# A change to a kernel

A Trainium2 kernel in raw Bass. Each change is traced through the code before it is run; then its result is given, and at the end why.

## The inputs

From the reference program:

~~~python
kernel_name = 'mk_gnn_resnorm_d2_gnn_r8_6b7390'
~~~

The reference program's inputs, by name, type and shape:

~~~text
x: float32 [1250, 512]
src: int32 [21250]
dst: int32 [21250]
edge_weight: float32 [21250]
node_vec1: float32 [1250, 1]
L0_gnn_f_w1: float32 [64, 16]
L0_gnn_f_b1: float32 [16]
L0_gnn_f_w2: float32 [16, 16]
L0_gnn_f_b2: float32 [16]
L0_gnn_s1_w: float32 [4, 16, 512]
L0_gnn_s1_b: float32 [4, 512]
L0_gnn_b1_w: float32 [4, 16, 512]
L0_gnn_b1_b: float32 [4, 512]
L0_gnn_wq: float32 [4, 512, 512]
L0_gnn_bq: float32 [4, 512]
L0_gnn_wk: float32 [4, 512, 512]
L0_gnn_bk: float32 [4, 512]
L0_gnn_wv: float32 [4, 512, 512]
L0_gnn_bv: float32 [4, 512]
L0_gnn_wo: float32 [4, 512, 512]
L0_gnn_bo: float32 [4, 512]
L0_gnn_s2_w: float32 [4, 16, 512]
L0_gnn_s2_b: float32 [4, 512]
L0_gnn_b2_w: float32 [4, 16, 512]
L0_gnn_b2_b: float32 [4, 512]
L0_gnn_m_w1: float32 [4, 512, 512]
L0_gnn_m_b1: float32 [4, 512]
L0_gnn_m_w2: float32 [4, 512, 512]
L0_gnn_m_b2: float32 [4, 512]
L1_gnn_weight: float32 [512, 512]
~~~

## The kernel

This version passes the check below. Parts that the changes do not touch are left out, as marked.

~~~python
from contextlib import ExitStack
import concourse.bass as bass
from concourse import mybir
ALU = mybir.AluOpType
ACT = mybir.ActivationFunctionType
AX = mybir.AxisListType
F32 = mybir.dt.float32
F32R = mybir.dt.float32r
BF16 = mybir.dt.bfloat16
F16 = mybir.dt.float16
I32 = mybir.dt.int32
P = 128
N = 1250
NT = -(-N // P)
NP = NT * P
LAST = N - (NT - 1) * P
D = 512
KT = D // P
H = 4
DH = D // H
LAYERS = 4
C16 = 16
FREQS = 32
EPS = 1e-5
SCALE = float(DH) ** -0.5
ABSENT = -1e30
E = 21250
GK = 3
GE = GK * P
NG = -(-E // GE)
WIN = 32
CHUNK_G = 4
NCH = NG // CHUNK_G
SBUFS = 4
AHEAD = SBUFS - 1
UNROLL_G = 2 * CHUNK_G
# ... lines 37 to 39 left out
GROUPS = NT // 2
PAIR = 2 * P
SLOTS = 6
STACK = SLOTS * C16 + 3
S1, S2, B1, B2, BV, BO, MB2 = range(7)
KINDS, CKINDS = 7, 4
BIAS_ROWS = 3 * LAYERS * KT
BIG = 3.0e38
# ... lines 48 to 53 stand in the diff
PI_IN = 3.1415925
WT_ROUNDS = ((0, 4), (4, 8), (8, NT))
ROUNDS = (
    [(0, d) for d in (0, 1, 2, 3)],
    [(0, d) for d in (4, 5, 6, 7)],
    [(0, 8), (0, 9), (1, 8), (1, 9)],
    [(1, d) for d in (0, 1, 2, 3)],
# ... lines 61 to 71 stand in the diff
    wo_ready=H * NT, x_added=H * NT,
    bn_done=2 * NT, centered=2 * NT, inverted=H * NT, var_eps=2 * NT, h_ready=2 * GROUPS, h_relu=2 * GROUPS, h_split=2 * GROUPS,
    m2_ready=NT, x_mlp=NT,
    piece_hi=4 * H + 2 * KT, piece_split=4 * H + 2 * KT, pads_zero=3,
    bias_cur=1,
)
def build(nc, T, out):
    ctx = ExitStack()
    with ctx:
        def sb(name, shape, dt, c=ctx):
            return c.enter_context(nc.sbuf_tensor(name, shape, dt))
# ... lines 83 to 88 stand in the diff
        cstack = sb("cstack", [STACK, NP], BF16)
        stacks = sb("stacks_sb", [STACK, KINDS, D], BF16)
        bias_all = sb("bias_all", [P, 3, LAYERS, KT], F32)
# ... lines 92 to 105 left out
        fcol_i = sb("fcol_i", [64, 1], I32)
        oT_hi = sb("oT_hi", [P, PAIR], F32R)
# ... lines 108 to 120 stand in the diff
            with ExitStack() as late:
                cpart = [sb(f"cpart{i}", [C16, NP], BF16, late) for i in range(3)]
            sin_a = sb("sin_a", [64, NP], F32, prep)
            sin_b = sb("sin_b", [64, NP], F32, prep)
            hcond = sb("hcond", [33, NP], F32, prep)
# ... lines 126 to 139 stand in the diff
            y2 = sb("y2", [P, 2, D], F32, mlp)
            mw_hi = [sb("mw1_hi", [P, KT, D], F32R, mlp)]
            mw_lo = [sb("mw1_lo", [P, KT, D], F32R, mlp)]
        with ExitStack() as fin:
# ... lines 144 to 189 stand in the diff
            return ps[:, b * 512 + lo:b * 512 + hi]
        S = {name: sem(name) for name in PER}
        piece_in = [sem(f"piece_in{i}") for i in range(2)]
        stacks1_in, stacks2_in = sem("stacks1_in"), sem("stacks2_in")
        noise_in, f_in, bias_in, x_in, edge_in = (sem(n) for n in ("noise_in", "f_in", "bias_in", "x_in", "edge_in"))
        pre_set, rows_in, row_parts, stack_out, stack_zero = (sem(n) for n in ("pre_set", "rows_in", "row_parts", "stack_out", "stack_zero"))
        rchain, dchain, sin_ready, emb_ready, hraw, hexp, hsilu = (sem(n) for n in ("rchain", "dchain", "sin_ready", "emb_ready", "hraw", "hexp", "hsilu"))
        cond_raw, cond_hi, cond_parts, cstack_in, iota_set = (sem(n) for n in ("cond_raw", "cond_hi", "cond_parts", "cstack_in", "iota_set"))
        table_zero, edges_ready, edges_turned, eplan = (sem(n) for n in ("table_zero", "edges_ready", "edges_turned", "eplan"))
        flag_read = sem("flag_read")
        a_dist, a_onehot = sem("a_dist"), sem("a_onehot")
        e_win, e_parts, e_onehot, e_sum, e_added, e_chain = (sem(n) for n in ("e_win", "e_parts", "e_onehot", "e_sum", "e_added", "e_chain"))
# ... lines 202 to 207 stand in the diff
        pool_passed, dve_passed, act_passed = sem("pool_passed"), sem("dve_passed"), sem("act_passed")
        z_ready, z_hi_done, z_split, pad_zero = (sem(n) for n in ("z_ready", "z_hi_done", "z_split", "pad_zero"))
        wt_in = [sem(f"wt_in{i}") for i in range(3)]
        wt_turned, wt_hi_done, wt_split, agg_ready, agg_added, res_ready = (sem(n) for n in ("wt_turned", "wt_hi_done", "wt_split", "agg_ready", "agg_added", "res_ready"))
        stored = [sem(f"stored{i}") for i in range(2)]
# ... lines 213 to 225 stand in the diff
            return slice(c * PAIR, (c + 1) * PAIR)
        NCHUNKS = ((0, 512), (512, 1024), (1024, NP))
        def round_view(PT, n, r):
# ... lines 229 to 232 left out
            j, d = ROUNDS[r][0]
# ... lines 234 to 253 stand in the diff
            sp.dma_start(out[j * P:j * P + n, :], res[0:n, j % 2, :]).then_inc(stored[j % 2], 16)
        block = ctx.enter_context(nc.Block())
        @block.sync
        def _(sp):
            for s in counted:
                sp.sem_inc(s, START)
            sp.wait_ge(pre_set, 1)
            sp.dma_start(sin_a[:, 0:N], T["node_vec1"].rearrange("n o -> o n").broadcast_to([64, N])).then_inc(noise_in, 16)
# ... lines 262 to 290 left out
            for i, part in enumerate(WEIGHT_PART):
                for k in range(CKINDS):
                    sp.dma_start(w_stack[i, :, k].rearrange("j l d -> j (l d)"),
                                 row_part[part][KINDS + k * C16:KINDS + (k + 1) * C16, :]).then_inc(stack_out, 16)
            for part in range(3):
                sp.dma_start(b_stack[part].rearrange("k l d -> k (l d)"), row_part[part][0:KINDS, :]).then_inc(stack_out, 16)
            sp.wait_ge(tables_done, 1)
            sp.dma_start(w_dram.rearrange("t p n -> p t n"), CW[:, 1]).then_inc(w_stored, 16)
# ... lines 299 to 304 stand in the diff
                                 w_stack[:, :, w, bass.ds(l, 1), :].rearrange("i j k o d -> (i j) k (o d)")).then_inc(loaded, 16)
                    sp.dma_start(stacks[SLOTS * C16:STACK, b, :],
# ... lines 307 to 340 stand in the diff
                    sp.wait_ge(wt_turned, 3 * (j - 2))
                sp.dma_start(prob[:, j % 3, 0:N], w_dram[j]).then_inc(wt_in[j % 3], 16)
# ... lines 343 to 349 left out
        def _(pool):
# ... lines 351 to 391 left out
            with pool.Fori(0, LAYERS) as l:
                def wait(name, n):
                    pool.wait_ge(S[name], START + l * PER[name] + n)
# ... lines 395 to 403 left out
                def rest(n):
                    wait("piece_hi", n + 1)
                    raw, hi, lo = piece_parts(n)
                    pool.tensor_tensor(lo, raw, hi.bitcast(F32), ALU.subtract).then_inc(S["piece_split"], 1)
# ... lines 408 to 412 left out
                def h_rest(c, half_):
                    wait("h_relu", 2 * c + half_ + 1)
                    pool.tensor_tensor(hT_lo[:, c % 2, 2 * half_:2 * half_ + 2, :], h32[:, half_],
                                       hT_hi[:, c % 2, 2 * half_:2 * half_ + 2, :].bitcast(F32), ALU.subtract)\
                        .then_inc(S["h_split"], 1)
# ... lines 418 to 428 stand in the diff
                    pool.memset(prob[:, b, N:NP], 0.0).then_inc(S["pads_zero"], 1)
                norm(0)
                norm(1)
                for h in range(H):
# ... lines 433 to 443 left out
                    if h < H - 1:
# ... lines 445 to 451 stand in the diff
                    h_rest(c, 0)
# ... lines 453 to 459 stand in the diff
                rsqrt(3 * NT - 2)
            pool.wait_ge(S["m2_ready"], START + LAYERS * NT)
            pool.memset(prob[:, :, N:NP], 0.0).then_inc(pad_zero, 1)
# ... lines 463 to 469 left out
        def _(act):
# ... lines 471 to 495 left out
            for t in range(NT):
# ... lines 497 to 500 left out
                if t >= 2:
# ... lines 502 to 507 stand in the diff
                def y_hi_(n):
                    t = n % NT
                    wait("y_turned", n + 1)
                    act.activation(yT_hi[:, :, nt(t)], bank(5 + n % 2).rearrange("p (k c) -> p k c", k=KT),
                                   ACT.Copy).then_inc(S["y_hi"], 1)
                def qk_hi_(h, c):
                    wait("qk_ready", GROUPS * h + c + 1)
                    b = qk_bank(h, c)
# ... lines 516 to 530 stand in the diff
                    if r == 0:
                        wait("o_ready", GROUPS * h + g)
                    o, i = round_view(PT_hi, n, r)
                    act.activation(o, i, ACT.Copy).then_inc(S["pt_hi"], 1)
                def o_hi_(h, g):
                    wait("o_ready", GROUPS * h + g + 1)
                    wait("wo_ready", NT * h + 2 * g)
                    act.activation(oT_hi[:], bank(7, 0, PAIR), ACT.Copy).then_inc(S["o_hi"], 1)
                def relu(c, half_):
# ... lines 540 to 545 left out
                    for i in range(2):
                        t = 2 * half_ + i
                        for o in (h32[:, half_, i, :], hT_hi[:, c % 2, t, :]):
# ... lines 549 to 582 stand in the diff
                        i = NT * h + 2 * g + 2
# ... lines 584 to 586 left out
                        for r in range(5):
                            pt_hi_(h, g, r)
                            if last and more:
# ... lines 590 to 609 stand in the diff
                        y_hi_(NT + 2 * c + 2)
                    relu(c, 1)
                    if c < GROUPS - 1:
# ... lines 613 to 619 stand in the diff
            for t in range(NT):
                act.wait_ge(x1_turned, t + 1)
                act.activation(yT_hi[:, :, nt(t)], bank(5 + t % 2).rearrange("p (k c) -> p k c", k=KT), ACT.Copy)\
                   .then_inc(x1_hi, 1)
                if t:
                    act.wait_ge(z_ready, t)
                    act.activation(z_hi[:, t - 1, :], bank(3 + (t - 1) % 2), ACT.Copy).then_inc(z_hi_done, 1)
# ... lines 627 to 637 left out
        def _(dve):
# ... lines 639 to 702 left out
            def window(c, first):
                off = eT[:, 1, :, first].rearrange("p b g -> p g b")
# ... lines 705 to 750 left out
            with dve.Else():
                with dve.Fori(0, NT) as s:
                    with dve.Fori(0, NG) as g:
                        for b in range(GK):
# ... lines 755 to 766 left out
                            for k in range(2):
                                dst = CW[:, k, bass.ds(s, 1), :].rearrange("p o n -> p (o n)")
# ... lines 769 to 771 left out
            def absences(t):
                if t >= 2:
                    dve.wait_ge(mask_done, t - 1)
                dve.tensor_scalar(absent[:, t % 2, :], CW[:, 0, t, :], 0.0, ABSENT, ALU.is_equal, ALU.mult).then_inc(mask_in, 1)
            dve.wait_ge(x_in, 32)
            absences(0)
            for t in range(NT):
                if t + 1 < NT:
                    absences(t + 1)
                if t < NT - 1:
# ... lines 782 to 788 stand in the diff
                    dve.bn_aggr(mv[:, t, :], bn[:, t % 2, :]).then_inc(S["stats_ready"], 1)
            dve.wait_ge(mask_done, NT)
            with dve.Fori(0, LAYERS) as l:
                def wait(name, n):
                    dve.wait_ge(S[name], START + l * PER[name] + n)
# ... lines 794 to 825 left out
                def y_lo_(n):
                    wait("y_hi", n + 1)
                    dve.tensor_tensor(yT_lo[:, :, nt(n % NT)], bank(5 + n % 2).rearrange("p (k c) -> p k c", k=KT),
                                      yT_hi[:, :, nt(n % NT)].bitcast(F32), ALU.subtract).then_inc(S["y_split"], 1)
                def qk_lo_(h, c):
                    wait("qk_hi", GROUPS * h + c + 1)
                    b = qk_bank(h, c)
                    for i, (hi, lo) in enumerate(((q_hi, q_lo), (k_hi, k_lo))):
                        m = dve.scalar_tensor_tensor(out=lo[:, pair(c)], in0=bank(b, i * PAIR, (i + 1) * PAIR),
# ... lines 835 to 852 stand in the diff
                    wait("exped", i + 1)
# ... lines 854 to 862 left out
                    dve.tensor_tensor(lo, i, hi.bitcast(F32), ALU.subtract).then_inc(S["pt_split"], 1)
# ... lines 864 to 872 left out
                def add_mlp(t):
                    wait("m2_ready", t + 1)
                    dve.tensor_tensor(x[:, t, :], bank(4 + 3 * (t % 2)), x[:, t, :], ALU.add).then_inc(S["x_mlp"], 1)
                for t in range(2):
# ... lines 877 to 900 stand in the diff
                        i = NT * h + 2 * g + 2
# ... lines 902 to 904 left out
                        for r in range(5):
                            pt_lo_(h, g, r)
                            if r == 0 and last and not more:
# ... lines 908 to 915 stand in the diff
                                add_wo(h, 2 * g - 2 + r // 2)
# ... lines 917 to 929 left out
                    if h < H - 1:
                        mask(NT * (h + 1))
# ... lines 932 to 938 stand in the diff
                add_wo(H - 1, NT - 2)
# ... lines 940 to 1027 left out
        def _(pe):
            def mm(o, a, b, start, stop):
                return pe.matmul(o, a, b, start=start, stop=stop)
            def mm3(o, a_hi, a_lo, b_hi, b_lo, start, stop):
                mm(o, a_hi, b_hi, start, False)
                mm(o, a_hi, b_lo, False, False)
                return mm(o, a_lo, b_hi, False, stop)
# ... lines 1035 to 1074 left out
            with pe.Else():
                with pe.Fori(0, NT) as s:
                    with pe.Fori(0, NG) as g:
                        for b in range(GK):
                            step = s * NG * GK + g * GK + b
                            pe.wait_ge(g_onehot, step + 1)
                            pe.wait_ge(g_chain, START + 3 * step)
                            for lo, hi in ((0, 512), (512, 1024), (1024, N)):
                                mm(ps[:, lo:hi], oh_src[:], oh_dst[:, 0, lo:hi], True, True)
                                for part in range(3):
                                    m = mm(ps[:, 1536 + lo:1536 + hi], oh_src[:], oh_dst[:, 1 + part, lo:hi],
                                           part == 0, part == 2)
                            m.then_inc(g_sum, 1)
# ... lines 1088 to 1094 stand in the diff
                    wait(*m_last[0])
                    m_last[0] = (name, n)
# ... lines 1097 to 1112 left out
                def turn_y(n):
# ... lines 1114 to 1118 left out
                    if n in (NT, NT + 1):
                        wait("pt_split", PER["pt_split"] - 1 + n - NT)
                    else:
                        wait("y_split", max(n - 1, 0))
                    y = y1[:, n % 3, :] if n < NT else y2[:, n % 2, :]
# ... lines 1124 to 1163 stand in the diff
                        if b in (0, 2, 3):
                            wait("masked", i if b == 2 else max(i - 1, 0))
                        lo, hi = max(b * 512, (i % 2) * N), min((b + 1) * 512, (i % 2 + 1) * N)
                        off = (i % 2) * N
# ... lines 1168 to 1176 left out
                def turn(h, g, r):
# ... lines 1178 to 1180 left out
                    if n < 2:
# ... lines 1182 to 1202 stand in the diff
                    t = 2 * g + j
                    take_m("x_added", NT * h + t + 1)
# ... lines 1205 to 1211 stand in the diff
                    mm3(bank(7), oT_hi[:, cols], oT_lo[:, cols], wo_hi[:], wo_lo[:], h > 0, True).then_inc(S["wo_ready"], 1)
                def hidden(c, half_):
                    n = 2 * c + half_
                    if c:
                        wait("h_relu", n - 1)
# ... lines 1217 to 1223 stand in the diff
                            m = mm3(bank(2 + half_, i * PAIR, (i + 1) * PAIR), mw_hi[0][:, k, nt(t)], mw_lo[0][:, k, nt(t)],
                                    yT_hi[:, k, pair(c)], yT_lo[:, k, pair(c)], k == 0, k == KT - 1)
                    m.then_inc(S["h_ready"], 1)
                def mlp_out(t):
# ... lines 1228 to 1230 left out
                    elif t:
                        wait("x_mlp", t - 1)
# ... lines 1233 to 1239 stand in the diff
                        m = mm3(o, hT_hi[:, c % 2, k, nt(j)], hT_lo[:, c % 2, k, nt(j)], mw_hi[1][:, k, :], mw_lo[1][:, k, :],
                                False, k == KT - 1)
                    m.then_inc(S["m2_ready"], 1)
                pe.wait_ge(stacks1_in, l * 16 * 2 + 16 * 2)
                cond(0)
# ... lines 1245 to 1263 stand in the diff
                        t = 2 * g + 2
                        if g:
                            out_heads(h, g - 1)
                        for r in range(5):
# ... lines 1268 to 1272 left out
                            elif last:
                                if r == 0:
                                    cond(NT)
                                if r == 4:
# ... lines 1277 to 1284 stand in the diff
                    if more:
                        wait("qk_split", GROUPS * (h + 2))
                        scores_a(h + 1, 0, 0)
                        scores_a(h + 1, 0, 1)
# ... lines 1289 to 1295 stand in the diff
                project(H - 1, GROUPS - 1, 0)
# ... lines 1297 to 1367 left out
def kernel(**inputs):
# ... lines 1369 to 1374 left out
    T = {name: nc.dram_tensor(f"in_{name}_dram", a.shape, _mybir.dt.from_np(a.dtype), kind="ExternalInput").ap()
# ... lines 1376 to 1380 left out
~~~

## The check

Each version is built for the chip and then run in the instruction-level simulator with its race detector on. The run must end, and the outputs must be finite and agree with the reference within bounds. A version can fail by a data race, a semaphore race, a deadlock, NaN or inf, wrong values, a read of memory that it has not written, or a refusal by the build. The simulator fills memory that was never written with NaN and refuses most reads of bytes that still belong to an earlier tile. The race detector takes semaphore waits and drains, with what follows from them, as order. Queue order serves between TensorE's matmuls and transposes, except in the row-tile case below; on another engine it does not order a compute instruction's write after an earlier compute instruction's read, whatever the distance. It also counts as data races, when nothing orders them, two engines on one PSUM bank and 32-partition quadrant, reads included; two matmuls from different row tiles of one tiling mode into one bank and quadrant; and two Pool instructions in which different Q7 cores both read or both write the same 16 partitions, the cores being counted from each operand's start partition. A wait on an engine's compute instruction covers its earlier compute instructions. Most reads of SBUF or PSUM bytes last written under another tensor's name are refused, padding included.

## Change 1, to the kernel above

~~~diff
--- before.py
+++ after.py
@@ -48,6 +48,7 @@
 COND_PART = (0, 0, 0, 1, 1, 2)
 WEIGHT_PART = (0, 1, 2, 0, 1, 0)
 START = NT
+CW_TAIL = 2 * NT * N - (4 * NP + 2 * KT * NP + 4 * NP)
 TWO_PI = 6.283185307179586
 TURN = (6.28125, 2029.0 / 2 ** 20, TWO_PI - 6.28125 - 2029.0 / 2 ** 20)
 MAGIC = 1.5 * 2 ** 23
@@ -61,11 +62,17 @@
     [(1, d) for d in (4, 5, 6, 7)],
 )
 assert NT == 10 and NG % UNROLL_G == 0 and UNROLL_G % SBUFS == 0
+LBUFS = 4
+assert H * NT % LBUFS == 0
+QKO = KT
+MLP1 = QKO + 3 * H
+MLP2 = MLP1 + KT
+JOBS = ("v0", "v1", "qk0", "v2", "v3", "qk1", "v4", "v5", "qk2", "v6", "v7", "qk3", "v8", "qk4", "v9")
 PER = dict(
     cond_ready=2 * NT, stats_ready=2 * NT, rstd_ready=2 * NT, y_ready=2 * NT, y_turned=2 * NT,
     y_hi=2 * NT, y_split=2 * NT,
     qk_ready=H * GROUPS, qk_hi=H * GROUPS, qk_split=H * GROUPS,
-    v_ready=H * GROUPS, v_hi=H * GROUPS, v_split=H * GROUPS,
+    v_ready=NT, v_hi=NT, v_split=NT,
     scores_ready=H * NT, masked=H * NT, exped=H * NT, recip_ready=H * NT, probs_ready=H * NT,
     turned=H * GROUPS * 5, pt_hi=H * GROUPS * 5, pt_split=H * GROUPS * 5,
     o_ready=H * GROUPS, o_hi=H * GROUPS, o_split=H * GROUPS,
@@ -83,6 +90,7 @@
         def sem(name):
             return ctx.enter_context(nc.semaphore(name))
         w_dram = nc.dram_tensor("w_table", [NT, P, N], F32).ap()
+        l_dram = nc.dram_tensor("l_table", [NT, P, N], F32).ap()
         w_stack = nc.dram_tensor("w_stack", [SLOTS, C16, CKINDS, LAYERS, D], BF16).ap()
         b_stack = nc.dram_tensor("b_stack", [3, KINDS, LAYERS, D], BF16).ap()
         ident = sb("ident", [P, P], F32)
@@ -108,13 +116,13 @@
         oT_lo = sb("oT_lo", [P, PAIR], F32R)
         with ExitStack() as prep:
             row_raw = sb("row_raw", [KINDS + CKINDS * C16, LAYERS * D], F32, prep)
-            row_part = [sb(f"row_part{i}", [KINDS + CKINDS * C16, LAYERS * D], BF16, prep) for i in range(3)]
+            row_part = [sb(f"row_part{i}", [KINDS + CKINDS * C16, LAYERS * D], BF16, prep) for i in range(2)]
         with ExitStack() as fin:
             lw_hi = sb("lw_hi", [P, KT, D], F32R, fin)
             lw_lo = sb("lw_lo", [P, KT, D], F32R, fin)
         piece = sb("piece", [P, 2, D], F32)
-        wqkv_hi = sb("wqkv_hi", [P, 3, KT, DH], F32R)
-        wqkv_lo = sb("wqkv_lo", [P, 3, KT, DH], F32R)
+        wqk_hi = sb("wqk_hi", [P, 2, KT, DH], F32R)
+        wqk_lo = sb("wqk_lo", [P, 2, KT, DH], F32R)
         wo_hi = sb("wo_hi", [P, D], F32R)
         wo_lo = sb("wo_lo", [P, D], F32R)
         with ExitStack() as prep:
@@ -126,14 +134,10 @@
             cpart32 = sb("cpart32", [C16, NP], F32, prep)
         x = sb("x", [P, NT, D], F32)
         with ExitStack() as fin:
-            z_hi = sb("z_hi", [P, NT, D], F32R, fin)
-            with ExitStack() as early:
-                x0 = sb("x0", [P, NT, D], F32, early)
-            z_lo = sb("z_lo", [P, NT, D], F32R, fin)
-            lw_raw = sb("lw_raw", [P, KT, D], F32, fin)
+            x0 = sb("x0", [P, NT, D], F32, fin)
         with ExitStack() as tables:
             CW = sb("CW", [P, 2, NT, N], F32, tables)
-        L = sb("L", [P, NT, N], F32)
+        Lr = sb("Lr", [P, LBUFS, NP], F32)
         yT_hi = sb("yT_hi", [P, KT, NP], F32R)
         yT_lo = sb("yT_lo", [P, KT, NP], F32R)
         with ExitStack() as mlp:
@@ -144,46 +148,58 @@
             res = sb("res", [P, 2, D], F32, fin)
         q_hi = sb("q_hi", [P, NP], F32R)
         q_lo = sb("q_lo", [P, NP], F32R)
-        with ExitStack() as edges:
-            eT = sb("eT", [P, 4, GK, NG + UNROLL_G], F32, edges)
-            wres = sb("wres", [P, GK, NG], F32, edges)
-            wpart = sb("wpart", [P, 3, NG, GK], BF16, edges)
-            iota_h = sb("iota_h", [P, NP], F16, edges)
-            grow = sb("grow", [1, 2, NG], F32, edges)
-            grow_i = sb("grow_i", [1, NG + 1], I32, edges)
-            viol = sb("viol", [1, 1], F32, edges)
-            with ExitStack() as load:
-                iota_i = sb("iota_i", [P, NP], I32, load)
-                bias_rows = sb("bias_rows", [BIAS_ROWS, P], F32, load)
-                src_i = sb("src_i", [NG, GE], I32, load)
-                dst_i = sb("dst_i", [NG, GE], I32, load)
-                ef = sb("ef", [NG, 4, GE], F32, load)
-                gcol = sb("gcol", [NG, 2], F32, load)
-            with ExitStack() as full:
-                oh_src = sb("oh_src", [P, P], BF16, full)
-                oh_dst = sb("oh_dst", [P, 4, N], BF16, full)
-            win = sb("win", [P, 2, CHUNK_G * GK, 4, WIN], BF16, edges)
-            onehot = sb("onehot", [P, SBUFS, GK, NP], BF16, edges)
-            dist = sb("dist", [P, 2, NP], F16, edges)
-        with ExitStack() as tables:
-            lnt = sb("lnt", [P, 2, N], F32, tables)
-            absent = sb("absent", [P, 2, N], F32, tables)
         k_hi = sb("k_hi", [P, NP], F32R)
         k_lo = sb("k_lo", [P, NP], F32R)
+        with ExitStack() as prep:
+            behind_tables = sb("behind_tables", [P, CW_TAIL], F32, prep)
+            with ExitStack() as edges:
+                eT = sb("eT", [P, 4, GK, NG + UNROLL_G], F32, edges)
+                wres = sb("wres", [P, GK, NG], F32, edges)
+                wpart = sb("wpart", [P, 3, NG, GK], BF16, edges)
+                iota_h = sb("iota_h", [P, NP], F16, edges)
+                grow = sb("grow", [1, 2, NG], F32, edges)
+                grow_i = sb("grow_i", [1, NG + 1], I32, edges)
+                viol = sb("viol", [1, 1], F32, edges)
+                with ExitStack() as load:
+                    iota_i = sb("iota_i", [P, NP], I32, load)
+                    bias_rows = sb("bias_rows", [BIAS_ROWS, P], F32, load)
+                    src_i = sb("src_i", [NG, GE], I32, load)
+                    dst_i = sb("dst_i", [NG, GE], I32, load)
+                    ef = sb("ef", [NG, 4, GE], F32, load)
+                    gcol = sb("gcol", [NG, 2], F32, load)
+                with ExitStack() as full:
+                    oh_src = sb("oh_src", [P, P], BF16, full)
+                    oh_dst = sb("oh_dst", [P, 4, N], BF16, full)
+                win = sb("win", [P, 2, CHUNK_G * GK, 4, WIN], BF16, edges)
+                onehot = sb("onehot", [P, SBUFS, GK, NP], BF16, edges)
+                dist = sb("dist", [P, 2, NP], F16, edges)
+                row_part.append(sb("row_part2", [KINDS + CKINDS * C16, LAYERS * D], BF16, edges))
+            with ExitStack() as tables:
+                lnt = sb("lnt", [P, 2, N], F32, tables)
+                absent = sb("absent", [P, 2, N], F32, tables)
         with ExitStack() as mlp:
             hT_hi = sb("hT_hi", [P, 2, KT, PAIR], F32R, mlp)
             hT_lo = sb("hT_lo", [P, 2, KT, PAIR], F32R, mlp)
             h32 = sb("h32", [P, 2, 2, PAIR], F32, mlp)
             mw_hi.append(sb("mw2_hi", [P, KT, D], F32R, mlp))
             mw_lo.append(sb("mw2_lo", [P, KT, D], F32R, mlp))
-            y1 = sb("y1", [P, 3, D], F32, mlp)
-        v_hi = sb("v_hi", [P, NT, DH], F32R)
-        v_lo = sb("v_lo", [P, NT, DH], F32R)
+        with ExitStack() as fin:
+            z_hi = sb("z_hi", [P, NT, D], F32R, fin)
+            z_lo = sb("z_lo", [P, NT, D], F32R, fin)
+        v_hi = sb("v_hi", [P, NT, D], F32R)
+        v_lo = sb("v_lo", [P, NT, D], F32R)
+        with ExitStack() as start_of_layer:
+            wv_hi = sb("wv_hi", [P, KT, D], F32R, start_of_layer)
+            wv_lo = sb("wv_lo", [P, KT, D], F32R, start_of_layer)
+        with ExitStack() as fin:
+            lw_raw = sb("lw_raw", [P, KT, D], F32, fin)
         with ExitStack() as fin:
             WT_hi = sb("WT_hi", [P, 2, NT, P], F32R, fin)
             WT_lo = sb("WT_lo", [P, 2, NT, P], F32R, fin)
         PT_hi = sb("PT_hi", [P, NT, PAIR], F32R)
         PT_lo = sb("PT_lo", [P, NT, PAIR], F32R)
+        with ExitStack() as start_of_layer:
+            y1 = sb("y1", [P, 3, D], F32, start_of_layer)
         prob = sb("prob", [P, 3, NP], F32)
         ps = ctx.enter_context(nc.psum_tensor("ps", [P, 8 * 512], F32))
         def bank(b, lo=0, hi=512):
@@ -202,6 +218,8 @@
         g_chain, g_onehot, g_sum, g_added = (sem(n) for n in ("g_chain", "g_onehot", "g_sum", "g_added"))
         tables_done, w_stored, mask_in, mask_ln, mask_done = (sem(n) for n in ("tables_done", "w_stored", "mask_in", "mask_ln", "mask_done"))
         x0_in = sem("x0_in")
+        l_stored = sem("l_stored")
+        l_in = [sem(f"l_in{i}") for i in range(LBUFS)]
         lw_in, lw_turned, lw_hi_done, lw_split = (sem(n) for n in ("lw_in", "lw_turned", "lw_hi_done", "lw_split"))
         fchain, fstats, frstd, x1_ready, x1_turned, x1_hi, x1_split = (sem(n) for n in ("fchain", "fstats", "frstd", "x1_ready", "x1_turned", "x1_hi", "x1_split"))
         fvar, x0_bn = sem("fvar"), sem("x0_bn")
@@ -213,13 +231,10 @@
         counted = [*S.values(), e_sum, e_chain, g_chain, a_dist, a_onehot]
         def t_bank(n):
             return 5 + n % 2
-        def v_bank(h, c):
-            return 7 if c else t_bank(PER["turned"] // H * h + 1)
+        def job_bank(name):
+            return (7, 2)[JOBS.index(name) % 2]
         def qk_bank(h, c):
-            return 2 + c % 3 if h else (2, 7)[c % 2]
-        def v_slot(h, g, r):
-            c = r + (1 if h else 2)
-            return c if g == 0 and c < GROUPS else None
+            return 2 + c % 3 if h else job_bank(f"qk{c}")
         def nt(t):
             return slice(t * P, (t + 1) * P)
         def pair(c):
@@ -234,20 +249,23 @@
             return PT[:, d:d + 4, j * P:(j + 1) * P], b.rearrange("p (d c) -> p d c", d=4)
         def pieces(h, g, r):
             if h == H - 1 and g == GROUPS - 1:
-                return {0: [4 * H], 1: [4 * H + 1], 3: [4 * H + 2], 4: [4 * H + 3]}.get(r, [])
-            if r == 1 and g == 0 and h:
-                return [4 * h + 3]
-            if r == 1 and 0 < g < 4 and h < H - 1:
-                return [4 * (h + 1) + g - 1]
+                return {0: [MLP1], 1: [MLP1 + 1], 3: [MLP1 + 2], 4: [MLP1 + 3]}.get(r, [])
+            if r == 1 and g == 0:
+                return [QKO + 3 * h + 2]
+            if r == 1 and 0 < g < 3 and h < H - 1:
+                return [QKO + 3 * (h + 1) + g - 1]
             return []
         def piece_parts(n):
             raw = piece[:, n % 2, :]
-            if n >= 4 * H:
-                which, t = divmod(n - 4 * H, KT)
+            if n < QKO:
+                return raw, wv_hi[:, n, :], wv_lo[:, n, :]
+            if n >= MLP1:
+                which, t = divmod(n - MLP1, KT)
                 return raw, mw_hi[which][:, t, :], mw_lo[which][:, t, :]
-            if n % 4 == 3:
+            what = (n - QKO) % 3
+            if what == 2:
                 return raw, wo_hi[:], wo_lo[:]
-            return raw.rearrange("p (t n) -> p t n", t=KT), wqkv_hi[:, n % 4], wqkv_lo[:, n % 4]
+            return raw.rearrange("p (t n) -> p t n", t=KT), wqk_hi[:, what], wqk_lo[:, what]
         def store(sp, j):
             n = P if j < NT - 1 else LAST
             sp.wait_ge(res_ready, j + 1)
@@ -299,6 +317,12 @@
             sp.wait_ge(w_stored, 16)
             sp.wait_ge(stack_zero, 1)
             sp.wait_ge(stack_out, 16 * (SLOTS * CKINDS + 3))
+            for t in range(NT):
+                sp.wait_ge(mask_done, t + 1)
+                sp.dma_start(l_dram[t], CW[:, 0, t, :]).then_inc(l_stored, 16)
+            sp.wait_ge(l_stored, 16 * NT)
+            for i in range(LBUFS):
+                sp.dma_start(Lr[:, i, 0:N], l_dram[i]).then_inc(l_in[i], 16)
             with sp.Fori(0, LAYERS) as l:
                 def load_stacks(w, b, loaded):
                     sp.dma_start(stacks[0:SLOTS * C16, w, :],
@@ -307,34 +331,36 @@
                                  b_stack[:, b, bass.ds(l, 1), :].rearrange("i k o d -> i k (o d)")).then_inc(loaded, 16)
                 def load_piece(n):
                     sp.wait_ge(S["piece_split"], START + l * PER["piece_split"] + max(n - 1, 0))
-                    if n < 4 * H:
-                        h, what = divmod(n, 4)
-                        if what < 3:
-                            w = T[("L0_gnn_wq", "L0_gnn_wk", "L0_gnn_wv")[what]]
+                    dst = piece[:, n % 2, :]
+                    if QKO <= n < MLP1:
+                        h, what = divmod(n - QKO, 3)
+                        if what < 2:
+                            w = T[("L0_gnn_wq", "L0_gnn_wk")[what]]
                             src = w[bass.ds(l, 1), :, h * DH:(h + 1) * DH].rearrange("o (t p) n -> p (o t) n", p=P)
-                            dst = piece[:, n % 2, :].rearrange("p (t n) -> p t n", t=KT)
+                            dst = dst.rearrange("p (t n) -> p t n", t=KT)
                         else:
                             src = T["L0_gnn_wo"][bass.ds(l, 1), h * DH:(h + 1) * DH, :].rearrange("o p n -> p (o n)")
-                            dst = piece[:, n % 2, :]
                     else:
-                        which, t = divmod(n - 4 * H, KT)
-                        src = T[("L0_gnn_m_w1", "L0_gnn_m_w2")[which]][bass.ds(l, 1), t * P:(t + 1) * P, :].rearrange("o p n -> p (o n)")
-                        dst = piece[:, n % 2, :]
+                        name, t = ("L0_gnn_wv", n) if n < QKO else (("L0_gnn_m_w1", n - MLP1) if n < MLP2 else ("L0_gnn_m_w2", n - MLP2))
+                        src = T[name][bass.ds(l, 1), t * P:(t + 1) * P, :].rearrange("o p n -> p (o n)")
                     sp.dma_start(dst, src).then_inc(piece_in[n % 2], 16)
                 sp.wait_ge(S["v_ready"], START + l * PER["v_ready"])
                 load_stacks(slice(S1, CKINDS, 2), slice(S1, BV + 1, 2), stacks1_in)
-                for n in range(4):
+                for n in range(QKO + 2):
                     load_piece(n)
                 sp.wait_ge(S["m2_ready"], START + l * NT)
                 load_stacks(slice(S2, CKINDS, 2), slice(S2, BO + 1, 2), stacks2_in)
                 sp.dma_start(stacks[SLOTS * C16:STACK, MB2:KINDS, :],
                              b_stack[:, MB2:KINDS, bass.ds(l, 1), :].rearrange("i k o d -> i k (o d)")).then_inc(stacks2_in, 16)
-                for n in range(4, PER["piece_split"]):
+                for n in range(QKO + 2, PER["piece_split"]):
                     load_piece(n)
             sp.wait_ge(S["masked"], START + LAYERS * PER["masked"])
-            sp.dma_start(lw_raw[:], T["L1_gnn_weight"].rearrange("(t p) d -> p t d", p=P)).then_inc(lw_in, 16)
+            for i in range(LBUFS):
+                sp.wait_ge(l_in[i], 16 * (LAYERS * H * NT // LBUFS + 1))
             sp.dma_start(x0[:, 0:NT - 1, :], T["x"][0:(NT - 1) * P, :].rearrange("(t p) d -> p t d", p=P)).then_inc(x0_in, 16)
             sp.dma_start(x0[0:LAST, NT - 1, :], T["x"][(NT - 1) * P:N, :]).then_inc(x0_in, 16)
+            sp.wait_ge(S["o_ready"], START + LAYERS * PER["o_ready"])
+            sp.dma_start(lw_raw[:], T["L1_gnn_weight"].rearrange("(t p) d -> p t d", p=P)).then_inc(lw_in, 16)
             sp.wait_ge(pad_zero, 1)
             for j in range(NT):
                 if j >= 3:
@@ -418,11 +444,9 @@
                 wait("h_relu", 0)
                 settled()
                 pool.tensor_copy(bias[:], bias_all[:, :, bass.ds(l, 1), :].rearrange("p k o t -> p k (o t)")).then_inc(S["bias_cur"], 1)
-                for n in range(2):
+                for n in range(QKO + 2):
                     rest(n)
                 rsqrt(NT - 1)
-                for n in range(2, 4):
-                    rest(n)
                 wait("y_turned", NT)
                 settled()
                 for b in range(3):
@@ -445,7 +469,7 @@
                         norm(NT * (h + 1))
                         norm(NT * (h + 1) + 1)
                 for n in range(2):
-                    rest(4 * H + KT + n)
+                    rest(MLP2 + n)
                 rsqrt(2 * NT - 2)
                 rsqrt(2 * NT - 1)
                 for c in range(GROUPS):
@@ -453,7 +477,7 @@
                     h_rest(c, 1)
                     if c == 0:
                         for n in range(2, KT):
-                            rest(4 * H + KT + n)
+                            rest(MLP2 + n)
                     if c:
                         for t in (2 * c - 2, 2 * c - 1):
                             rsqrt(2 * NT + t)
@@ -502,6 +526,7 @@
                     act.wait_ge(mask_done, t - 1)
                 act.activation(lnt[:, t % 2, :], CW[:, 0, t, :], ACT.Ln, bias=tiny[:]).then_inc(mask_ln, 1)
             act.wait_ge(w_stored, 16)
+            act.wait_ge(l_stored, 16 * NT)
             with act.Fori(0, LAYERS) as l:
                 def wait(name, n):
                     act.wait_ge(S[name], START + l * PER[name] + n)
@@ -516,15 +541,16 @@
                     act.activation(q_hi[:, pair(c)], bank(b, 0, PAIR), ACT.Identity, bias=bias[:, 0, h:h + 1])
                     act.activation(k_hi[:, pair(c)], bank(b, PAIR, 512), ACT.Identity, bias=bias[:, 1, h:h + 1])\
                        .then_inc(S["qk_hi"], 1)
-                def v_hi_(h, c):
-                    wait("v_ready", GROUPS * h + c + 1)
-                    act.activation(v_hi[:, 2 * c:2 * c + 2, :], bank(v_bank(h, c), 0, PAIR).rearrange("p (t c) -> p t c", t=2),
-                                   ACT.Copy).then_inc(S["v_hi"], 1)
+                def v_hi_(t):
+                    wait("v_ready", t + 1)
+                    act.activation(v_hi[:, t, :], bank(job_bank(f"v{t}")), ACT.Copy).then_inc(S["v_hi"], 1)
                 def exp(i):
                     wait("masked", i + 1)
                     buf = prob[:, i % 3, 0:N]
                     act.activation(buf, buf, ACT.Exp, bias=nmax[:, i % 4:i % 4 + 1], scale=-1.0,
                                    accum_out=rsum[:, i % 4:i % 4 + 1]).then_inc(S["exped"], 1)
+                    wait("masked", i + 1)
+                    act.dma_start(Lr[:, i % LBUFS, 0:N], l_dram[(i + LBUFS) % NT]).then_inc(l_in[i % LBUFS], 16)
                 def pt_hi_(h, g, r):
                     n = (GROUPS * h + g) * 5 + r
                     wait("turned", n + 1)
@@ -549,34 +575,34 @@
                             m = act.activation(o, bank(2 + half_, i * PAIR, (i + 1) * PAIR), ACT.Relu, bias=bias[:, 2, t:t + 1])
                     m.then_inc(S["h_relu"], 1)
                 def piece_hi(n):
-                    if n >= 4 * H:
-                        if n < 4 * H + KT:
-                            wait("masked", H * NT)
-                        else:
-                            wait("o_ready", H * GROUPS)
-                    elif n % 4 < 3:
-                        wait(("qk_ready", "qk_ready", "v_ready")[n % 4], GROUPS * (n // 4))
+                    if n < QKO:
+                        wait("o_ready", 0)
+                    elif n >= MLP2:
+                        wait("o_ready", H * GROUPS)
+                    elif n >= MLP1:
+                        wait("masked", H * NT)
+                    elif (n - QKO) % 3 < 2:
+                        wait("qk_ready", GROUPS * ((n - QKO) // 3))
                     else:
-                        wait("wo_ready", NT * (n // 4))
+                        wait("wo_ready", NT * ((n - QKO) // 3))
                     act.wait_ge(piece_in[n % 2], l * 8 * PER["piece_split"] + 16 * (n // 2 + 1))
                     raw, hi, _ = piece_parts(n)
                     act.activation(hi, raw, ACT.Copy).then_inc(S["piece_hi"], 1)
-                piece_hi(0)
-                piece_hi(1)
+                for n in range(QKO + 2):
+                    piece_hi(n)
                 wait("m2_ready", 0)
                 for t in range(NT):
                     y_hi_(t)
-                    if t in (1, 3):
-                        piece_hi(2 + t // 2)
-                    if t == 3:
+                    if t == 1:
                         wait("bias_cur", 1)
-                    if t % 2 and t >= 3:
-                        qk_hi_(0, (t - 3) // 2)
+                    if t:
+                        v_hi_(t - 1)
+                    if t % 2 == 0 and t:
+                        qk_hi_(0, t // 2 - 1)
                 qk_hi_(0, GROUPS - 1)
-                v_hi_(0, 0)
+                v_hi_(NT - 1)
                 exp(0)
                 exp(1)
-                v_hi_(0, 1)
                 for h in range(H):
                     for g in range(GROUPS):
                         last, more = g == GROUPS - 1, h < H - 1
@@ -590,20 +616,16 @@
                                 qk_hi_(h + 1, r)
                             if r == 2 and not last:
                                 exp(i)
-                            if v_slot(h, g, r):
-                                v_hi_(h, v_slot(h, g, r))
                             for n in pieces(h, g, r):
                                 piece_hi(n)
                     o_hi_(h, GROUPS - 1)
                     if h < H - 1:
                         exp(NT * (h + 1))
                         exp(NT * (h + 1) + 1)
-                        v_hi_(h + 1, 0)
-                wait("v_ready", H * GROUPS)
                 y_hi_(NT)
                 y_hi_(NT + 1)
                 for n in range(2):
-                    piece_hi(4 * H + KT + n)
+                    piece_hi(MLP2 + n)
                 for c in range(GROUPS):
                     relu(c, 0)
                     if c < GROUPS - 1:
@@ -613,7 +635,7 @@
                         y_hi_(NT + 2 * c + 3)
                     if c == 0:
                         for n in range(2, KT):
-                            piece_hi(4 * H + KT + n)
+                            piece_hi(MLP2 + n)
             for t in range(KT):
                 act.wait_ge(lw_turned, t + 1)
                 act.activation(lw_hi[:, t, :], bank(5 + t % 2), ACT.Copy).then_inc(lw_hi_done, 1)
@@ -782,7 +804,7 @@
                     dve.bn_stats(bn[:, t % 2, :], x[:, t, :]).then_inc(S["bn_done"], 1)
                 dve.wait_ge(mask_in, t + 1)
                 dve.wait_ge(mask_ln, t + 1)
-                dve.scalar_tensor_tensor(out=L[:, t, :], in0=lnt[:, t % 2, :], scalar=1.0 / SCALE,
+                dve.scalar_tensor_tensor(out=CW[:, 0, t, :], in0=lnt[:, t % 2, :], scalar=1.0 / SCALE,
                                          in1=absent[:, t % 2, :], op0=ALU.mult, op1=ALU.add).then_inc(mask_done, 1)
                 if t < NT - 1:
                     dve.wait_ge(S["bn_done"], START + t + 1)
@@ -835,18 +857,19 @@
                                                      scalar=bias[:, i, h:h + 1], in1=hi[:, pair(c)].bitcast(F32),
                                                      op0=ALU.add, op1=ALU.subtract)
                     m.then_inc(S["qk_split"], 1)
-                def v_lo_(h, c):
-                    wait("v_hi", GROUPS * h + c + 1)
-                    dve.tensor_tensor(v_lo[:, 2 * c:2 * c + 2, :], bank(v_bank(h, c), 0, PAIR).rearrange("p (t c) -> p t c", t=2),
-                                      v_hi[:, 2 * c:2 * c + 2, :].bitcast(F32), ALU.subtract).then_inc(S["v_split"], 1)
+                def v_lo_(t):
+                    wait("v_hi", t + 1)
+                    dve.tensor_tensor(v_lo[:, t, :], bank(job_bank(f"v{t}")), v_hi[:, t, :].bitcast(F32),
+                                      ALU.subtract).then_inc(S["v_split"], 1)
                 def mask(i):
                     wait("scores_ready", i + 1)
                     if i >= 3:
                         g, j = divmod(i - 3, 2)
                         wait("turned", 5 * g + (5 if j else 3))
+                    dve.wait_ge(l_in[i % LBUFS], l * (16 * H * NT // LBUFS) + 16 * (i // LBUFS + 1))
                     settled()
                     off = (i % 2) * N
-                    dve.tensor_tensor_reduce(prob[:, i % 3, 0:N], ps[:, off:off + N], L[:, i % NT, :], -SCALE, BIG,
+                    dve.tensor_tensor_reduce(prob[:, i % 3, 0:N], ps[:, off:off + N], Lr[:, i % LBUFS, 0:N], -SCALE, BIG,
                                              ALU.add, ALU.min, nmax[:, i % 4:i % 4 + 1]).then_inc(S["masked"], 1)
                 def recip(i):
                     r = slice(i % 4, i % 4 + 1)
@@ -877,24 +900,25 @@
                     center(t)
                     norm(t)
                 for t in range(NT):
+                    if t >= 2:
+                        v_lo_(t - 2)
+                    if t == 3:
+                        wait("bias_cur", 1)
+                    if t % 2 and t >= 3:
+                        qk_lo_(0, (t - 3) // 2)
                     if t + 2 < NT:
                         center(t + 2)
-                    if t == 4:
-                        wait("bias_cur", 1)
-                    if t % 2 == 0 and t >= 4:
-                        qk_lo_(0, (t - 4) // 2)
                     y_lo_(t)
                     if t + 2 < NT:
                         norm(t + 2)
                     if t == 3:
                         stats(NT - 1)
-                qk_lo_(0, GROUPS - 2)
+                v_lo_(NT - 2)
                 qk_lo_(0, GROUPS - 1)
-                v_lo_(0, 0)
+                v_lo_(NT - 1)
                 mask(0)
                 mask(1)
                 recip(0)
-                v_lo_(0, 1)
                 for h in range(H):
                     for g in range(GROUPS):
                         last, more = g == GROUPS - 1, h < H - 1
@@ -908,8 +932,6 @@
                                 center(NT)
                             if last and more:
                                 qk_lo_(h + 1, r)
-                            if v_slot(h, g, r):
-                                v_lo_(h, v_slot(h, g, r))
                             if r == 1 and last and not more:
                                 norm(NT)
                             if g and r in (0, 2):
@@ -932,7 +954,6 @@
                         add_wo(h, NT - 2)
                         recip(NT * (h + 1))
                         mask(NT * (h + 1) + 1)
-                        v_lo_(h + 1, 0)
                         add_wo(h, NT - 1)
                 y_lo_(NT)
                 y_lo_(NT + 1)
@@ -1088,7 +1109,7 @@
             pe.wait_ge(cstack_in, 16 * SLOTS)
             pe.wait_ge(tables_done, 1)
             with pe.Fori(0, LAYERS) as l:
-                m_last = [("x_mlp", 0)]
+                m_last = [("v_split", NT)]
                 def wait(name, n):
                     pe.wait_ge(S[name], START + l * PER[name] + n)
                 def take_m(name, n):
@@ -1124,40 +1145,41 @@
                     for k in range(KT):
                         m = pe.transpose(bank(5 + n % 2, k * P, (k + 1) * P), y[:, k * P:(k + 1) * P], ident[:])
                     m.then_inc(S["y_turned"], 1)
+                def job_bank_free(name):
+                    j = JOBS.index(name)
+                    if j < 2:
+                        wait(("x_mlp", "h_relu")[j], 0)
+                        return
+                    was = JOBS[j - 2]
+                    if was[0] == "v":
+                        wait("v_split", int(was[1]) + 1)
+                    else:
+                        wait("qk_split", int(was[2]) + 1)
                 def qk(h, c):
                     if h == 0:
                         wait("y_split", 2 * c + 2)
-                        wait("qk_split", max(c - 1, 0))
-                        if c < 2:
-                            wait(("h_relu", "x_mlp")[c], 0)
+                        job_bank_free(f"qk{c}")
                     elif c < 3:
                         wait("masked", NT * h)
                     else:
                         wait("qk_split", GROUPS * h + c - 2)
                     if c == 0:
-                        wait("piece_split", 4 * h + 2)
+                        wait("piece_split", QKO + 3 * h + 2)
                     for i in range(2):
                         o = bank(qk_bank(h, c), i * PAIR, (i + 1) * PAIR)
                         for k in range(KT):
-                            m = mm3(o, wqkv_hi[:, i, k, :], wqkv_lo[:, i, k, :], yT_hi[:, k, pair(c)], yT_lo[:, k, pair(c)],
+                            m = mm3(o, wqk_hi[:, i, k, :], wqk_lo[:, i, k, :], yT_hi[:, k, pair(c)], yT_lo[:, k, pair(c)],
                                     k == 0, k == KT - 1)
                     m.then_inc(S["qk_ready"], 1)
-                def values(h, c):
-                    if c:
-                        take_m("v_split", GROUPS * h + c + 1)
-                    elif h == 0:
-                        wait("y_split", NT)
-                    else:
-                        wait("pt_split", PER["pt_split"] // H * h)
-                    if c == 0:
-                        wait("piece_split", 4 * h + 3)
-                    for j in range(2):
-                        t = 2 * c + j
-                        o = bank(v_bank(h, c), j * P, (j + 1) * P)
-                        mm(o, cstack[:, nt(t)], stacks[:, BV, h * DH:(h + 1) * DH], True, False)
-                        for k in range(KT):
-                            m = mm3(o, yT_hi[:, k, nt(t)], yT_lo[:, k, nt(t)], wqkv_hi[:, 2, k, :], wqkv_lo[:, 2, k, :],
-                                    False, k == KT - 1)
+                def values(t):
+                    wait("y_split", t + 1)
+                    job_bank_free(f"v{t}")
+                    if t == 0:
+                        wait("piece_split", QKO)
+                    o = bank(job_bank(f"v{t}"))
+                    mm(o, cstack[:, nt(t)], stacks[:, BV, :], True, False)
+                    for k in range(KT):
+                        m = mm3(o, yT_hi[:, k, nt(t)], yT_lo[:, k, nt(t)], wv_hi[:, k, :], wv_lo[:, k, :], False, k == KT - 1)
                     m.then_inc(S["v_ready"], 1)
                 def scores(i, chunks):
                     for b in chunks:
@@ -1182,21 +1204,17 @@
                         wait("y_split", NT - 1 + n)
                     else:
                         wait("pt_split", n - 1)
-                    if g == 0 and r == 1:
-                        wait("v_split", GROUPS * h + 1)
                     for at, (j, d) in enumerate(ROUNDS[r]):
                         m = pe.transpose(bank(5 + n % 2, at * P, (at + 1) * P), prob[:, (NT * h + 2 * g + j) % 3, d * P:(d + 1) * P],
                                          ident[:])
                     m.then_inc(S["turned"], 1)
                 def out_heads(h, g):
                     take_m("o_split", GROUPS * h + g + 1)
-                    if g == 0:
-                        wait("v_split", GROUPS * (h + 1))
                     order = (8, 9, 0, 1, 2, 3, 4, 5, 6, 7)
                     for d in order:
                         if d in (8, 0, 4):
                             wait("pt_split", (GROUPS * h + g) * 5 + {8: 3, 0: 4, 4: 5}[d])
-                        m = mm3(bank(7, 0, PAIR), v_hi[:, d, :], v_lo[:, d, :], PT_hi[:, d, :], PT_lo[:, d, :],
+                        m = mm3(bank(7, 0, PAIR), v_hi[:, d, h * DH:(h + 1) * DH], v_lo[:, d, h * DH:(h + 1) * DH], PT_hi[:, d, :], PT_lo[:, d, :],
                                 d == order[0], d == order[-1])
                     m.then_inc(S["o_ready"], 1)
                 def project(h, g, j):
@@ -1205,7 +1223,7 @@
                     if j == 0:
                         wait("o_split", GROUPS * h + g + 1)
                     if g == 0 and j == 0:
-                        wait("piece_split", 4 * h + 4)
+                        wait("piece_split", QKO + 3 * h + 3)
                     cols = slice(j * P, (j + 1) * P)
                     if h == 0:
                         mm(bank(7), cstack[:, nt(t)], stacks[:, BO, :], True, False)
@@ -1217,7 +1235,7 @@
                     if half_ == 0:
                         wait("y_split", NT + 2 * c + 2)
                     if n == 0:
-                        wait("piece_split", 4 * H + KT)
+                        wait("piece_split", MLP2)
                     for i in range(2):
                         t = 2 * half_ + i
                         for k in range(KT):
@@ -1233,7 +1251,7 @@
                     if j == 0:
                         wait("h_split", 2 * c + 2)
                     if t == 0:
-                        wait("piece_split", 4 * H + 2 * KT)
+                        wait("piece_split", MLP2 + KT)
                     o = bank(4 + 3 * j)
                     mm(o, cstack[:, nt(t)], stacks[:, MB2, :], True, False)
                     for k in range(KT):
@@ -1245,19 +1263,18 @@
                 cond(1)
                 for t in range(NT):
                     turn_y(t)
-                    if t == 2:
-                        qk(0, 0)
-                    if t % 2 and t >= 5:
-                        qk(0, (t - 3) // 2)
+                    if t:
+                        values(t - 1)
+                    if t % 2 == 0 and t:
+                        qk(0, t // 2 - 1)
                 qk(0, GROUPS - 1)
-                values(0, 0)
+                values(NT - 1)
                 pe.wait_ge(stacks2_in, l * 16 * 3 + 16 * 3)
                 wait("qk_split", GROUPS)
                 wait("pads_zero", 3)
                 for t in range(2):
                     scores_a(0, t, 0)
                     scores_a(0, t, 1)
-                values(0, 1)
                 for h in range(H):
                     for g in range(GROUPS):
                         last, more = g == GROUPS - 1, h < H - 1
@@ -1277,8 +1294,6 @@
                                     cond(NT + 1)
                             elif r < 4:
                                 scores_a(h, t + r // 2, r % 2)
-                            if v_slot(h, g, r):
-                                values(h, v_slot(h, g, r))
                             if g and r == 0:
                                 project(h, g - 1, 0)
                     out_heads(h, GROUPS - 1)
@@ -1289,7 +1304,6 @@
                         project(h, GROUPS - 1, 0)
                         scores_a(h + 1, 1, 0)
                         scores_a(h + 1, 1, 1)
-                        values(h + 1, 0)
                         project(h, GROUPS - 1, 1)
                 turn_y(NT)
                 turn_y(NT + 1)
~~~

### Trace

Step 1. Hunks in order.
- Constants: CW_TAIL, LBUFS=4, QKO=4, MLP1=16, MLP2=20, JOBS; v_ready/v_hi/v_split become NT per layer.
- DRAM l_dram.
- SBUF: row_part2 moves into edges; wqkv becomes wqk; x0 stands alone; L becomes Lr (4 slots); k moves ahead of the edge buffers with behind_tables as filler; z, v (now full D), wv, lw_raw and y1 are re-placed.
- Semaphores l_stored, l_in[4]. job_bank gives banks 7/2.
- pieces and piece_parts are renumbered.
- SP: mask table stored to l_dram, Lr filled, piece order, tail loads.
- Pool: six early rests.
- ACT: v_hi_, refill DMA in exp, piece_hi waits.
- DVE: mask table in place over CW[:,0], v_lo_, l_in wait.
- PE: values(t), job_bank_free, m_last, dropped v_split waits.

Step 2. Space, in fp32 words per partition from the start of Lr. Lr 0–5120, yT to 15360, q and k to 20480. CW is 2·10·1250 = 25000, and CW_TAIL is 25000−20480 = 4520, so edges start at 25000, clear of CW. Edges take about 2016 small words, win 1536, onehot 7680, dist 1280, then row_part2 about 37512–38536. Permanent: v 20480–30720, PT 30720–35840, prob to 39680. The replaced layout had L 12500 + yT 10240 + q/k 5120 + v 2560 + PT 5120 + prob 3840 = 39380, plus 1024 more words of wqkv. The new total is 724 words smaller, so it fits. Before x, lw_hi/lw_lo take 4096 words, exactly piece 1024 + wqk 2048 + wo 1024; row_raw plus two row_parts also take 4096. x is not touched.

Step 3. In-place mask table. DVE writes `out=CW[:, 0, t, :]`. Its readers are absences(t) on DVE, covered by `dve.wait_ge(mask_in, t + 1)`, and ACT Ln, covered by `mask_ln, t + 1`. SP stores after `mask_done, t + 1`. SP fills Lr (over CW[:,0]) only after `l_stored, 16 * NT`. ACT writes yT_hi over CW after w_stored and l_stored; yT_lo, q and k follow through y_hi and qk_ready. Ordered.

Step 4. Lr ring. Can mask(i) read the wrong tile or a half-landed one? Slot i%4 first holds l_dram[i]; exp(i) waits masked i+1, then loads tile (i+4)%10. For i=37 that is tile 1 into slot 1, and layer l+1's mask(1) wants tile 1. Counts per slot: 16 initially, then 10 refills a layer. mask(5) in layer 0 waits 32; layer 1's mask(0) waits 160+16 = 176, which is exactly 11 DMAs. A refill starts only after the mask that waited for the preceding one, so a slot semaphore never has two DMAs in flight. The Trainium skill's DMA page asks for one semaphore per in-flight slot; that is met. The last SP wait is 16·41, the total count. l_dram reads by ACT stand behind l_stored. Only 0:N of Lr is read.

Step 5. Job order and banks. PE issues v0 (t=1), v1, qk0 (t=2), v2, v3, qk1, ..., v8 (t=9), qk4, v9. This equals JOBS. Banks: v0 7, v1 2, qk0 7, v2 2, v3 7, qk1 2, ..., v8 7, qk4 2, v9 7. First uses wait x_mlp 0 (bank 7) and h_relu 0 (bank 2). qk0 waits v_split 1, v2 waits v_split 2, v3 waits qk_split 1, qk4 waits qk_split 4, v9 waits v_split 9. ACT reads precede DVE's through v_hi/qk_hi, so the split counts cover both readers.

Step 6. Deadlock in that phase? DVE order: y_lo0, y_lo1, v_lo0, y_lo2, v_lo1, qk_lo0, y_lo3, v_lo2, y_lo4, v_lo3, qk_lo1, ..., v_lo7, qk_lo3, y_lo9, v_lo8, qk_lo4, v_lo9. ACT keeps the same job order. PE's qk0 needs v_lo0, which stands behind y_lo1 and behind center and norm 3, whose cond PE issues in turn_y(1). PE's turn_y(5) needs center and norm 5 at DVE t=3, behind v_lo1 and qk_lo0, both issued by PE by t=2. values(9) needs y_split 10 and v_split 9; v_lo8 stands before qk_lo4. No cycle.

Step 7. Pieces. ACT does piece_hi(0..5) before any y_hi; pool rests 0..5 before rsqrt(NT-1), and rest needs only piece_hi; SP loads n after piece_split n−1. Later numbers: h=0 gives 6, 7, 8; h=1 gives 9, 10, 11; h=3 gives 15; then 16–19 and 20–23. The total is 24 = PER["piece_split"], and 8·24 = 192 per parity per layer matches `l * 8 * PER["piece_split"]`. wo of head 0 (piece 6) is awaited by project(0,0,0) as QKO+3 = 7. Pool's loop over pieces is left out.

Step 8. wv shares bytes with PT. Its overwrite waits `wait("o_ready", 0)`, all of the last layer's out_heads. PT_hi is next written after a turned count that PE reaches past values(9). On layer 0 it covers onehot, whose use ends before tables_done and w_stored.

Step 9. v shares bytes with hT, h32 and mw2. Next-layer v_hi stands behind m2_ready 0 and v_ready; PE waited h_split, so pool's h32 reads are over. mw2 writes wait o_ready H·GROUPS. For layer 0, absent and lnt were read by DVE before y_split, which v_ready follows.

Step 10. y1 shares bytes with prob slots 0 and 1. DVE centers after its own pt_lo waits, which cover the last transposes. Pool rewrites the pads after y_turned NT, and mask rewrites 0:N. No stale name is left to read. row_part2 under prob is read before stack_out, which precedes stacks1_in, hence y_turned.

Step 11. Removed waits. The old v_split waits in turn and out_heads: `m_last = [("v_split", NT)]` makes the first out_heads wait for all v. Values no longer use banks 5/6; turn n<2 waits y_split. ACT's v_ready wait before y_hi(NT) protected yT; y_turned NT+1 on PE covers all values and qk. Were cond to call take_m early, it would hang, but cond is left out; since it also runs among head 3's steps there is no printed sign of that. SP's early v_ready for stacks1: the BV, S1 and B1 reads precede v9.

Step 12. Tail. x0 fills exactly Lr's 5120 words after masked and all l_in. lw_raw (over PT_hi) waits o_ready; WT over lw_raw comes after ACT's lw_turned waits. z lies over v and hT, written after z_ready. The changed matmuls (`values`, `qk`, `out_heads`) have widths of 512 or 256, and the v_hi column slice for head h is a legal stationary operand.

Step 13. No fault was found. The riskiest new access is ACT's refill of Lr under DVE's mask read; `wait("masked", i + 1)` and the per-slot l_in wait close it. Remaining doubt lies in the left-out cond and pool lines. The forecast is a pass.

Verdict before the run: it passes the check (chance of passing: 82 in 100).

### Result

The version passed the check. It also gave the right result on a Trainium2 chip.

## Why change 1 passed

A near version failed with a data race:

~~~text
RaceCondition: Single-core race (core 0)
WRITE(cpart0) without proper synchronization with prior op WRITE(row_part2) which is Activation instruction #5, but this WRITE is only synchronized with Activation instructions through #4.
Prior Instruction I-1138 : ACT Activation wait:S[rchain]>=3 out=[dt.bfloat16@row_part2_set:[[2048, 71], [1, 2048]]] in=[dt.float32@row_raw_set:[[2048, 71], [1, 2048]], 0, 1, 0] func=ActivationFunctionType.Copy  update:S[row_parts]++1
Current Instruction I-1140 : ACT Activation wait:S[cond_raw]>=1 out=[dt.bfloat16@cpart0_set:[[1280, 16], [1, 1280]]] in=[dt.float32@ps_set+1536:[[4096, 16], [1, 1280]], 0, 1, 0] func=ActivationFunctionType.Copy  update:S[cond_hi]++1
~~~

From that version to this one:

~~~diff
--- before.py
+++ after.py
@@ -117,5 +117,5 @@
         with ExitStack() as prep:
             row_raw = sb("row_raw", [KINDS + CKINDS * C16, LAYERS * D], F32, prep)
-            row_part = [sb(f"row_part{i}", [KINDS + CKINDS * C16, LAYERS * D], BF16, prep) for i in range(3)]
+            row_part = [sb(f"row_part{i}", [KINDS + CKINDS * C16, LAYERS * D], BF16, prep) for i in range(2)]
         with ExitStack() as fin:
             lw_hi = sb("lw_hi", [P, KT, D], F32R, fin)
@@ -174,4 +174,5 @@
                 onehot = sb("onehot", [P, SBUFS, GK, NP], BF16, edges)
                 dist = sb("dist", [P, 2, NP], F16, edges)
+                row_part.append(sb("row_part2", [KINDS + CKINDS * C16, LAYERS * D], BF16, edges))
             with ExitStack() as tables:
                 lnt = sb("lnt", [P, 2, N], F32, tables)
@@ -444,9 +445,7 @@
                 settled()
                 pool.tensor_copy(bias[:], bias_all[:, :, bass.ds(l, 1), :].rearrange("p k o t -> p k (o t)")).then_inc(S["bias_cur"], 1)
-                for n in range(QKO):
+                for n in range(QKO + 2):
                     rest(n)
                 rsqrt(NT - 1)
-                for n in range(QKO, QKO + 2):
-                    rest(n)
                 wait("y_turned", NT)
                 settled()
~~~

The decisive place is where `row_part2` lives. `piece` (1024 words), `wqk_hi`/`wqk_lo` (2048) and `wo_hi`/`wo_lo` (1024) now end 4096 words after the start of `row_raw`. `row_raw` takes 2048 words and each row part 1024, so `range(2)` also ends at 4096. With `range(3)`, `row_part2` covers 4096 to 5120, where the preparation buffers after `wo_lo` begin. The message names that pair: ACT writes `row_part2` (I-1138) and then `cpart0` (I-1140), synchronized only through instruction #4. The deciding rule is the check's: queue order alone does not order the two ACT writes. In the kernel before the change, `wqkv_hi`/`wqkv_lo` took 3072 words, so the three parts fitted exactly under 5120.

`row_part.append(...)` places the third part after `dist`, about words 37512 to 38536 from the start of `Lr`, under `prob`. `prob` is first written after the stack loads and `y_turned`.

The move of `rest(4)` and `rest(5)` before `rsqrt(NT - 1)` matters too. DVE reaches `stats(NT - 1)` behind `qk_lo_(0, 0)`, and `qk(0, 0)` waits for `piece_split` 6. The near order therefore likely deadlocked behind the race; this was not run, and the body of `rsqrt` is not printed.

The trace in hindsight. The forecast was right. Step 2 decided it: it counted 4096 words on both sides and put `row_part2` at 37512 to 38536, and step 10 closed its reads before `prob`. Step 2 looked at `x` and did not name `cpart0`, the buffer in the reported race. Step 7 noted that Pool's six rests precede `rsqrt(NT-1)`, but step 6 did not follow the cycle through `stats(NT - 1)` that this order avoids. Steps 7 and 11 left Pool's loop and `cond` open; the pass shows no hang in the simulated run.

To carry over. When a shrinking long-lived buffer had overlaid preparation buffers, add up both stacks again and see which later buffer the old ones now reach. When work is added ahead of a statistic in one engine's order, check that the engine waiting for that statistic does not still owe that work its input.
